# Two graph message-passing layers with residual layer normalisation on node features

A Trainium2 kernel in raw Bass, and a series of changes to it. Each change is traced through the code, then its result is given.

The edges are cut into `S` tiles of `EP * CH` = 2000, and a flag `near_i` chooses between a windowed path and a gather path for both layers. On the windowed path PE, ACT and DVE run `run_steps`, working on different steps of the same pipeline while Pool gathers source rows into four slots of `gath` by the indices in `idx_now`. PE turns rows, applies the weights and scatters through one-hot matrices into PSUM; ACT moves PSUM to SBUF; DVE splits values into bf16 and fp16 parts and applies the reflections. Between the two passes `node_update` forms the normalised node rows, and the table of them is stored to DRAM for the second pass. Apart from each engine's program order, all order comes from explicit semaphores, among them counted signals between engines, and `Chain` links that make DVE wait for its own previous result.

## The inputs

The reference program's inputs, by name, type and shape:

~~~text
x: float32 [3125, 16]
src: int32 [100000]
dst: int32 [100000]
edge_attr_8: float32 [100000, 8]
node_vec1: float32 [3125, 1]
L0_gnn_W_msg_tp: float32 [16, 8, 16]
L0_gnn_W_msg_lin: float32 [16, 16]
L0_gnn_W_upd_tp: float32 [16, 16, 16]
L0_gnn_W_upd_lin: float32 [16, 16]
L1_gnn_W1: float32 [64, 32]
L1_gnn_b1: float32 [64]
L1_gnn_W2: float32 [16, 64]
L1_gnn_b2: float32 [16]
~~~

## The kernel

This version passes the check below. Parts that the changes do not touch are left out, as marked.

~~~python
from contextlib import ExitStack
import concourse.bass as bass
from concourse import mybir
ALU = mybir.AluOpType
ACT = mybir.ActivationFunctionType
F32 = mybir.dt.float32
BF16 = mybir.dt.bfloat16
F16 = mybir.dt.float16
I16 = mybir.dt.int16
I32 = mybir.dt.int32
AX = mybir.AxisListType.X
EP = 125
CH = 16
Q = 4
QC = CH // Q
P = 128
NB = 5
NA = 5
BLOCKS = NA * NB
WIN = 2
PADB = 32
LEAD = 6
STEPS = 4
PARTS = 3
PARTS2 = 2
Z_SCALE = 2.0 ** 13
NORM_EPS = 1e-5
DEG_FLOOR = 1e-5
UNIT_FLOOR = 1e-12
def bcast(ap, shape):
    return ap.broadcast_to(list(shape))
class Chain:
    def __init__(self, eng, sem, per_step=0):
        self.eng, self.sem, self.per, self.base, self.k = eng, sem, per_step, 0, 0
    def step(self, s):
        assert self.k in (0, self.per)
        self.base, self.k = s * self.per, 0
    def link(self, ins, between=None):
        self.k += 1
        ins.then_inc(self.sem, 1)
        if between is not None:
            between()
        self.eng.wait_ge(self.sem, self.base + self.k)
# ... lines 44 to 56 left out
def run_steps(eng, tiles, step, depth):
    for t in range(LEAD):
        step(t, t)
    with eng.Fori(LEAD, tiles - STEPS + 1, STEPS) as i:
        for u in range(STEPS):
            step(i + u, LEAD + u)
    for t in range(tiles, tiles + depth):
        step(t, t)
def landed(s, k, dmas, slots=2):
    return s * (16 // slots * dmas) + (16 - 16 // slots * k) * dmas
def live(t, j, tiles):
    return -1 if isinstance(t, int) and not 0 <= t - j < tiles else 0
def early(s, n):
    return isinstance(s, int) and s < n
def gnn_resnorm_kernel(nc, x, src, dst, dst_flat, edge_attr, w_msg_tp, w_msg_lin, w_upd_tp, w_upd_lin,
                       w1_t, b1, w2_t, b2, out):
    N, D = x.shape
    E = dst_flat.shape[0]
    DE = edge_attr.shape[2] // CH
    HID = b1.shape[0]
    S = E // (EP * CH)
    C = S * CH
    FULLB, TAIL = N // P, N % P
    KM = D * DE
    MW = PARTS * D + 2
    TE = EP * CH
    RW = 2 * D
    HALF = CH // 2
    UPD = (BLOCKS + 1) // 2
    GW = NA * MW
    XW = PARTS * D
    YW = PARTS2 * D
    YG = NA * YW
    NT = NB * P
    assert S * EP * CH == E and S % 2 == 0 and (S - LEAD) % STEPS == 0 and KM == P and BLOCKS * P >= N and 2 * HID == P
    with ExitStack() as ctx:
        def sb(name, shape, dt=F32):
            return ctx.enter_context(nc.sbuf_tensor(name, shape, dt))
        def ps(name, shape):
            return ctx.enter_context(nc.psum_tensor(name, shape, F32))
        def sem(name):
            return ctx.enter_context(nc.semaphore(name))
        table_s = nc.dram_tensor("table_s", (BLOCKS * P, 2 * D), F32, kind="Internal").ap()
        dst16 = nc.dram_tensor("dst16", (E,), I16, kind="Internal").ap()
        table_d = nc.dram_tensor("table_d", (BLOCKS * P, 2 * D), F32, kind="Internal").ap()
# ... lines 102 to 105 left out
        iota_n = sb("iota_n", [P, NT], I16)
        iota_p = sb("iota_p", [P, 1], I32)
        part_id = sb("part_id", [P, 1])
        ident = sb("ident", [P, P])
# ... lines 110 to 112 left out
        bd_msg = sb("bd_msg", [P, P])
        bd_upd = sb("bd_upd", [P, P])
        w1 = sb("w1", [P, 2, 2 * HID])
        w2 = sb("w2", [2 * HID, 2 * D])
        bias1 = sb("bias1", [2 * HID, 1])
        bias2 = sb("bias2", [PARTS, CH, 2, D])
        bias2_parts = sb("bias2_parts", [PARTS, CH, 2, D], BF16)
        ones_parts = sb("ones_parts", [PARTS, P], BF16)
        past_row = sb("past_row", [PARTS, 1])
        idx = [sb("src_idx", [EP, C], I32), sb("dst_idx", [EP, C], I32)]
        idx_now = sb("idx_now", [EP, 4, 2, CH], I32)
        within = [sb("src_within", [EP, C]), sb("dst_within", [EP, C])]
        within_win = within[1][:].bitcast(I16).rearrange("p (c t) -> p c t", t=2)
        TEP = TE + 4
        near_or_span = sb("near_or_span", [P, 2 * WIN * TEP], BF16)
        hot_t = near_or_span[:].rearrange("p (k w e) -> p k w e", k=2, w=WIN)
        in_span = [sb("src_in_span", [EP, C, NA, 2], BF16)[:],
                   near_or_span[0:EP, 0:C * NA * 2].rearrange("p (c a t) -> p c a t", a=NA, t=2)]
        xn = sb("xn", [P, BLOCKS, D])
# ... lines 132 to 135 left out
        tmp = sb("tmp", [P, BLOCKS, D])
        tmp2 = sb("tmp2", [P, BLOCKS, D])
        stat = sb("stat", [P, BLOCKS])
        root = sb("root", [P, BLOCKS])
# ... lines 140 to 271 left out
        table_out = sem("table_out")
        rows2_in = [sem("rows2_in0"), sem("rows2_in1")]
        xt_pe = sem("xt_pe")
        xt_out = sem("xt_out")
        h_pe = sem("h_pe")
        h_out = sem("h_out")
        v_pe = sem("v_pe")
        v_out = sem("v_out")
        msg2_made = sem("msg2_made")
        house_chain = sem("house_chain")
        split2_chain = sem("split2_chain")
        prod2_made = sem("prod2_made")
        hot2_made = sem("hot2_made")
        hot2_used = sem("hot2_used")
        prod2_used = sem("prod2_used")
        acc2_zero = sem("acc2_zero")
        acc2_done = sem("acc2_done")
        sums2_out = sem("sums2_out")
        out_ready = sem("out_ready")
        out_stored = sem("out_stored")
        x_lo = x[0:FULLB * P, :].rearrange("(h p) d -> p h d", p=P)
        out_lo = out[0:FULLB * P, :].rearrange("(h p) d -> p h d", p=P)
        N_WEIGHT_DMAS = 2 + 2 * 8 + 3 * 2 + 3 * 2
        block = ctx.enter_context(nc.Block())
        @block.sync
        def _(sp):
            sp.dma_start(idx[0][:], src).then_inc(idx_in, 16)
            sp.dma_start(idx[1][:], dst).then_inc(idx_in, 16)
            sp.dma_start(dst_int, dst_flat.rearrange("(p k) -> p k", p=EP)).then_inc(idx_in, 16)
            def load_attr(s, k):
                sp.dma_start(attr[:, k].rearrange("p c j -> p (c j)"),
                             edge_attr[bass.ds(s, 1)].rearrange("o p f -> (o p) f")).then_inc(attr_in[k], 16)
            load_attr(0, 0)
            load_attr(1, 1)
            sp.wait_ge(consts_ready, 1)
            sp.dma_start(xn[:, 0:FULLB, :], x_lo).then_inc(nodes_in, 16)
# ... lines 308 to 326 left out
            def load_dst(s, k, landed_in):
                sp.dma_start(dst_all[:, k, :],
                             bcast(dst16.rearrange("(s e) -> s e", s=S)[bass.ds(s, 1), :], (P, TE))).then_inc(landed_in[k], 16)
            sp.wait_ge(near_known, 1)
            is_near = sp.value_load(near_i[0:1, 0:1], min_val=0, max_val=1)
# ... lines 332 to 362 left out
        def _(pool):
            nc.gpsimd.iota(iota_n[:], [[1, NT]], base=0, channel_multiplier=0).then_inc(iota_made, 1)
            nc.gpsimd.iota(iota_p[:], [[0, 1]], base=0, channel_multiplier=1).then_inc(iota_made, 1)
            nc.gpsimd.iota(block_start[:], [[P, BLOCKS - 1]], base=P, channel_multiplier=0).then_inc(iota_made, 1)
            pool.wait_ge(idx_in, 48)
            def hold(signal, count):
                pool.wait_ge(signal, count)
                pool.sem_inc(pool_held, 1)
            def gather(rows, table, which, k, c, signal):
                nc.gpsimd.indirect_dma_start(
                    rows, None, table, bass.IndirectOffsetOnAxis(ap=idx_now[:, k, which, c:c + 1], axis=0)
                ).then_inc(signal, 16)
            def place_indices(which, s, k, copied, count):
                nc.gpsimd.tensor_copy(idx_now[:, k, which, :],
                                      idx[which][:, bass.ds(s * CH, CH)]).then_inc(copied, 1)
                hold(copied, count)
            def first_rows(s, k):
                if not early(s, 2):
                    hold(outer_made, s - 1)
                place_indices(1, s, k, idx_placed, s + 1)
                for c in range(CH):
                    gather(xj[:, k, c, :], x, 1, k, c, rows_in[k])
            def second_rows(s, k):
                if not early(s, 2):
                    hold(msg2_made, s - 1)
                place_indices(0, s, k, idx2_placed, s * 2 + 1)
                place_indices(1, s, k, idx2_placed, s * 2 + 2)
                for c in range(CH):
                    gather(gath[:, k, c, 0:2, :].rearrange("p a d -> p (a d)"), table_s, 0, k, c, rows2_in[k])
                    gather(gath[:, k, c, 2:4, :].rearrange("p a d -> p (a d)"), table_d, 1, k, c, rows2_in[k])
            def source_rows(s, r):
                if not early(s, 4):
                    hold(msg2_made, s - 3)
                place_indices(0, s, r, idx2_placed, s + 1)
                for c in range(CH):
                    gather(gath[:, r, c, 0:2, :].rearrange("p a d -> p (a d)"), table_s, 0, r, c, near_rows[r])
            pool.wait_ge(near_known, 1)
            is_near = pool.value_load(near_i[0:1, 0:1], min_val=0, max_val=1)
            with pool.If(is_near == 1):
                pool.wait_ge(table_out, 16)
                for s in range(LEAD):
                    source_rows(s, s % 4)
                with pool.Fori(LEAD, S - STEPS + 1, STEPS) as i:
                    for u in range(STEPS):
                        source_rows(i + u, (LEAD + u) % 4)
            with pool.Else():
                first_rows(0, 0)
                first_rows(1, 1)
                with pool.Fori(2, S - 1, 2) as i:
                    first_rows(i, 0)
                    first_rows(i + 1, 1)
                pool.wait_ge(table_out, 32)
                second_rows(0, 0)
                second_rows(1, 1)
                with pool.Fori(2, S - 1, 2) as i:
                    second_rows(i, 0)
                    second_rows(i + 1, 1)
        @block.tensor
        def _(pe):
            T = nc.tensor
            def clear_acc(done):
                for bank in range(3):
                    ins = T.matmul(acc[:, bank, :], zeros[:, 0:P], zeros[:], start=True, stop=False,
                                   skip_group_check=True)
                ins.then_inc(done, 1)
# ... lines 428 to 437 left out
            def turn(s, k, q):
# ... lines 439 to 445 left out
                ins.then_inc(turned_pe, 1)
            def messages(s, k, q, slot):
                pe.wait_ge(turned_out, s * Q + q + 1)
                if q == 0 and not early(s, 1 + slot):
                    pe.wait_ge(msg_made, s - slot)
                for j in range(QC):
                    c = q * QC + j
# ... lines 453 to 495 left out
            def near_first(t, r):
                def turn_if(q):
                    if 0 <= live(t, 2, S):
                        turn(t - 2, (r - 2) % 2, q)
                def msg_if(q):
                    if 0 <= live(t, 2, S):
                        messages(t - 2, (r - 2) % 2, q, 0)
                def pick_if(half):
                    if 0 <= live(t, 0, S):
                        pick(t, r % 2, half, (mm[:, 1, :], vv)[half], hot_t_made, win_tab_made,
                             picked_out, picked_pe)
                def add_if(first, last):
                    if 0 <= live(t, 4, S):
                        add_sources(t - 4, (r - 4) % 2, range(first, last), hots, prod, prod_made, hots_made, scattered)
# ... lines 510 to 526 left out
                add_if(13, 16)
            def layer_rows(s, slot, q, banks, arrived):
                if q == 0:
                    arrived()
# ... lines 531 to 558 left out
            def near_second(t, r):
                s = t - 2
                def arrived():
                    pe.wait_ge(near_rows[(r - 2) % 4], landed(s, (r - 2) % 4, CH, 4))
                    pe.wait_ge(picked2_out, s + 1)
                def rows_if(q):
                    if 0 <= live(t, 2, S):
                        layer_rows(s, (r - 2) % 4, q, 1, arrived)
                def hidden_if(q):
                    if 0 <= live(t, 2, S):
                        hidden(s, q, 1)
                def vectors_if(q):
                    if 0 <= live(t, 2, S):
                        vectors(s, q)
                def pick_if(half):
                    if 0 <= live(t, 0, S):
                        pick_sum(t, r % 2, half)
                def add(first, last):
                    if live(t, 4, S) < 0:
                        return
                    s4, k4 = t - 4, (r - 4) % 2
                    add_sources(s4, k4, range(first, last), hots2, prod2, prod2_made, hots2_made, None)
                    if first == 0 and not early(s4, 1):
                        pe.wait_ge(wtile_out, s4)
                    for c in range(first, last):
                        for w in range(WIN):
                            ins = T.matmul(mm[:, 1, w * YW:(w + 1) * YW], win_hot[:, k4, c, w * P:(w + 1) * P],
                                           parts2[:, k4, 1, c, :], start=(c == 0 and w == 0),
                                           stop=False, skip_group_check=True)
                    if last == CH:
                        ins.then_inc(scattered2, 1)
                rows_if(0)
                add(0, 2)
                hidden_if(0)
                rows_if(1)
                add(2, 4)
                vectors_if(0)
                hidden_if(1)
                rows_if(2)
                add(4, 6)
                vectors_if(1)
                hidden_if(2)
                rows_if(3)
                add(6, 8)
                vectors_if(2)
                hidden_if(3)
                add(8, 10)
                vectors_if(3)
                add(10, 12)
                pick_if(0)
                add(12, 14)
                pick_if(1)
                add(14, 16)
# ... lines 612 to 633 left out
                def arrived():
                    pe.wait_ge(rows2_in[k], landed(s, k, 2 * CH))
# ... lines 636 to 687 left out
            def node_update():
                turn_and_apply(agg, bd_msg, 1, 1)
                pe.wait_ge(node_dve, 2)
                upd_turn(0)
                for n in range(1, UPD):
                    upd_turn(n)
                    upd_apply(n - 1)
                upd_apply(UPD - 1)
                turn_and_apply(aggl, bd_upd, 3, UPD + 3)
                pe.wait_ge(sums_out, 3)
                clear_acc(acc2_zero)
            def mark(done):
                T.matmul(vv[0:2, 0:2], zeros[:, 0:2], zeros[:, 0:2], start=True, stop=True).then_inc(done, 1)
# ... lines 701 to 723 left out
        def _(act):
            A = nc.scalar
            def copy_turned(s, q):
                act.wait_ge(turned_pe, s * Q + q + 1)
                if not (early(s, 1) and q < 2):
                    act.wait_ge(msg_pe, s * Q + q - 1)
                A.activation(outer_t[:, q % 2, 0:QC * EP], tp[:, q % 2, 0:QC * EP], ACT.Copy).then_inc(turned_out, 1)
            def out_messages(s, k, slot):
                act.wait_ge(msg_pe, s * Q + Q)
                if not early(s, 2):
                    act.wait_ge(part_made, s - 1)
                A.activation(msg[:, k].rearrange("p c t d -> p (c t d)")[:, 0:CH * D],
                             mm[0:EP, k * slot, 0:CH * D], ACT.Silu,
# ... lines 737 to 744 left out
            def near_first(t, r):
# ... lines 746 to 760 left out
                if 0 <= live(t, 0, S):
                    act.wait_ge(hot_t_made, WIN * (t + 1))
                    for w in range(WIN):
                        if not (early(t, 1) and w == 0):
                            act.wait_ge(counted, WIN * t + w)
                        A.activation(count_junk, hot_t[:, r % 2, w, 0:TE], ACT.Copy,
                                     accum_out=counts[:, bass.ds(t, 1), w]).then_inc(counted, 1)
            def copy_rows(s, q, banks):
                act.wait_ge(xt_pe, s * Q + q + 1)
# ... lines 770 to 772 left out
            def relu(s, q, banks):
                act.wait_ge(h_pe, s * Q + q + 1)
                if not (early(s, 1) and q < 2):
                    act.wait_ge(v_pe, s * Q + q - 1)
                A.activation(h[:, q % 2, 0:QC * EP], mm[:, q % banks, 0:QC * EP], ACT.Relu,
                             bias=bias1[:, 0:1]).then_inc(h_out, 1)
            def copy_vectors(s, k):
                act.wait_ge(v_pe, (s + 1) * Q)
                if not early(s, 2):
                    act.wait_ge(msg2_made, s - 1)
                A.activation(v[:, k].rearrange("p c t d -> p (c t d)"), vv[0:EP, :], ACT.Copy).then_inc(v_out, 1)
                A.activation(vsq[:, k].rearrange("p c t d -> p (c t d)"), vv[0:EP, :], ACT.Square).then_inc(v_out, 1)
            def near_second(t, r):
                if 0 <= live(t, 0, S):
                    place_window(t, r % 2, PARTS * RW, picked2_pe, t - 1, win_tab2_made)
                if 0 <= live(t, 2, S):
                    for q in range(Q):
                        copy_rows(t - 2, q, 1)
                        relu(t - 2, q, 1)
                    copy_vectors(t - 2, (r - 2) % 2)
                if 0 <= live(t, 0, S):
                    act.wait_ge(picked2_pe, t + 1)
                    if not early(t, 4):
                        act.wait_ge(msg2_made, t - 3)
                    A.activation(gath[:, r % 4, :, 2:4, :], tp[0:EP, 1, 0:CH * RW].rearrange("p (c f d) -> p c f d", c=CH, f=2),
                                 ACT.Copy).then_inc(picked2_out, 1)
                if 0 <= live(t, 4, S):
                    act.wait_ge(scattered2, t - 4 + 1)
                    if not early(t - 4, 1):
                        act.wait_ge(wsum_added, t - 4)
                    A.activation(wtile[:], mm[:, 1, 0:WIN * YW], ACT.Copy, scale=1.0 / Z_SCALE).then_inc(wtile_out, 1)
            def front2(s, k):
                copy_rows(s, 0, 2)
# ... lines 806 to 813 left out
            def out_messages_two(s, k):
                for q in range(Q):
                    copy_turned(s, q)
                out_messages(s, k, 1)
            def none(s, k):
                pass
            def copy_sums(done, out_sem, scale=1.0):
                act.wait_ge(done, 1)
                for bank in range(3):
                    A.activation(sums[:, bank, :], acc[:, bank, :], ACT.Copy, scale=scale).then_inc(out_sem, 1)
            def give_root(value):
                A.activation(root[:], value[:], ACT.Sqrt).then_inc(root_given, 1)
            def node_update():
                act.wait_ge(node_dve, 1)
                give_root(deg)
                act.wait_ge(node_pe, 1)
                A.activation(turned[:, 0, :], tp[:, 0, :], ACT.Copy).then_inc(node_act, 1)
                for n in range(UPD):
                    act.wait_ge(node_pe, 3 + (0 if n == 0 else 2 * n - 1))
                    if n >= 2:
                        act.wait_ge(node_pe, 3 + 2 * (n - 1))
                    w = min(4, 2 * (BLOCKS - 2 * n)) * P
                    A.activation(turned[:, n % 2, 0:w], tp[:, n % 2, 0:w], ACT.Copy).then_inc(node_act, 1)
                act.wait_ge(node_pe, 2 + 2 * UPD)
                A.activation(aggl[:, 0:BLOCKS, :].rearrange("p b d -> p (b d)"), mm[:, 1, 0:BLOCKS * D], ACT.Silu,
                             scale=float(D * D) ** -0.5).then_inc(node_act, 1)
                act.wait_ge(node_pe, 3 + 2 * UPD)
                A.activation(turned[:, 0, :], tp[:, 0, :], ACT.Copy).then_inc(node_act, 1)
                act.wait_ge(root_asked, 1)
                give_root(stat)
            act.wait_ge(near_known, 1)
            is_near = act.value_load(near_i[0:1, 0:1], min_val=0, max_val=1)
            with act.If(is_near == 1):
                act.wait_ge(tab_made, 1)
                run_steps(act, S, near_first, 2)
                copy_sums(acc_done, sums_out)
                act.wait_ge(cnt_pe, 1)
                A.activation(counts_t[:], tp[0:S * WIN, 1, 0:P], ACT.Copy).then_inc(cnt_out, 1)
                node_update()
                act.wait_ge(tab_made, 2)
                run_steps(act, S, near_second, 4)
                copy_sums(acc2_done, sums2_out, 1.0 / Z_SCALE)
# ... lines 856 to 864 left out
        def _(dve):
            V = nc.vector
            ch = Chain(dve, setup)
            link = ch.link
            V.memset(zeros[:], 0.0)
            V.memset(xn[:], 0.0)
            V.memset(agg[:], 0.0)
            V.memset(aggl[:], 0.0)
            V.memset(bd_msg[:], 0.0)
            V.memset(bd_upd[:], 0.0)
            V.memset(w1[:], 0.0)
            V.memset(w2[:], 0.0)
            V.memset(ones_row[:], 1.0)
            V.memset(ones_parts[:], 1.0)
            V.memset(rows_tab[:], 0.0)
            link(V.memset(parts, 1.0))
            dve.wait_ge(iota_made, 3)
            link(V.tensor_copy(part_id[:], iota_p[:]))
            link(V.tensor_scalar(ident[:], iota_n[:, 0:P], part_id[:, 0:1], None, ALU.is_equal))
            V.tensor_scalar(part_id[:], part_id[:], 1.0, None, ALU.mult).then_inc(consts_ready, 1)
            dve.wait_ge(consts_ready, 1)
            dve.wait_ge(idx_in, 48)
            V.tensor_copy(dst_short[:], dst_int).then_inc(dst16_made, 1)
            def place(which):
                link(V.tensor_copy(fidx, idx[which][:]))
                link(V.tensor_scalar(span, fidx, float(NT), None, ALU.is_ge))
                for a in range(2, NA):
                    link(V.scalar_tensor_tensor(out=span, in0=fidx, scalar=float(NT * a), in1=span,
                                                op0=ALU.is_ge, op1=ALU.add))
                link(V.scalar_tensor_tensor(out=within[which][:], in0=span, scalar=-float(NT), in1=fidx,
                                            op0=ALU.mult, op1=ALU.add))
                for twice in range(2):
                    ins = V.tensor_tensor(in_span[which][:, :, :, twice],
                                          bcast(iota_n[0:EP, 0:NA].unsqueeze(1), (EP, C, NA)),
                                          bcast(span.unsqueeze(2), (EP, C, NA)), ALU.is_equal)
                link(ins)
            link(V.tensor_copy(fidx, idx[1][:]))
            tiles_of = fidx.rearrange("p (s c) -> p s c", c=CH)
            link(V.tensor_reduce(ends[:, 0, :], tiles_of, AX, ALU.min))
            link(V.tensor_reduce(ends[:, 1, :], tiles_of, AX, ALU.max))
            V.tensor_scalar(ends[:, 1, :], ends[:, 1, :], -1.0, None, ALU.mult).then_inc(ends_dve, 1)
            dve.wait_ge(ends_pe, 1)
            V.tensor_reduce(end_col[:], tp[0:2 * S, 0, 0:EP], AX, ALU.min).then_inc(ends_dve, 1)
# ... lines 908 to 913 left out
            link(V.scalar_tensor_tensor(out=near_row[:], in0=base[:], scalar=float(P), in1=end_row[:, 1, :],
                                        op0=ALU.mult, op1=ALU.add))
            link(V.tensor_scalar(near_row[:], near_row[:], -float(WIN * P), None, ALU.is_gt))
            link(V.tensor_reduce(near[:], near_row[:], AX, ALU.min))
            for w in range(WIN):
                ins = V.tensor_scalar(base_row[:, :, w], base[:], float(w), None, ALU.add)
            ins.then_inc(ends_dve, 1)
            dve.wait_ge(ends_dve, 3)
            V.tensor_copy(near_i[:], near[:]).then_inc(near_known, 1)
            dve.wait_ge(ends_pe, 3)
            link(V.tensor_scalar(window[:].rearrange("p s w -> p (s w)"), mm[:, 0, 0:S * WIN], float(P), None,
                                 ALU.mult))
            for twice in range(2):
                ins = V.tensor_tensor(within_win[:, :, twice].rearrange("p (s c) -> p s c", c=CH), tiles_of,
                                      bcast(window[0:EP, :, 0].unsqueeze(2), (EP, S, CH)), ALU.subtract)
            link(ins)
            link(V.tensor_scalar(window[:].rearrange("p s w -> p (s w)"), window[:].rearrange("p s w -> p (s w)"),
                                 part_id[:, 0:1], None, ALU.add))
            link(V.tensor_copy(base_col[:], mm[0:S * WIN, 1, 0:1]))
            link(V.tensor_scalar(select[:], iota_n[0:S * WIN, 0:BLOCKS], base_col[:, 0:1], None, ALU.is_equal))
            place(0)
            schain = Chain(dve, split_chain, 4)
            wchain = Chain(dve, split2_chain, 3)
            nch = Chain(dve, node_chain)
            nl = nch.link
            def split_messages(s, k, more=None):
                schain.step(s)
                dve.wait_ge(msg_made, s + 1)
                m = msg[:, k].rearrange("p c t d -> p (c t d)")[:, 0:CH * D].rearrange("p (c d) -> p c d", c=CH)
                rst = rest.rearrange("p c t d -> p (c t d)")[:, 0:CH * D].rearrange("p (c d) -> p c d", c=CH)
                if not early(s, 1):
                    dve.wait_ge(prod_made, s)
                schain.link(V.tensor_copy(parts[:, :, 0:D], m), more)
                schain.link(V.tensor_tensor(rst, m, parts[:, :, 0:D], ALU.subtract), more)
                schain.link(V.tensor_copy(parts[:, :, D:2 * D], rst), more)
                schain.link(V.tensor_tensor(rst, rst, parts[:, :, D:2 * D], ALU.subtract), more)
                V.tensor_copy(parts[:, :, 2 * D:3 * D], rst).then_inc(part_made, 1)
                if more is not None:
                    more()
                dve.wait_ge(part_made, s + 1)
            def spread(target, which, s, source, width):
                full = (EP, CH, NA, width // 2, 2)
                return V.tensor_tensor(
                    target.rearrange("p c a (m t) -> p c a m t", t=2),
                    bcast(source.rearrange("p c (m t) -> p c m t", t=2).unsqueeze(2), full),
                    bcast(in_span[which][:, bass.ds(s * CH, CH), :, :].unsqueeze(3), full), ALU.mult)
            def make_outer(s, k):
                if not early(s, 2):
# ... lines 962 to 964 left out
            def turned_onehots(s, k, arrived, picked, count, made):
                dve.wait_ge(arrived[k], landed(s, k, 1))
                if not early(s, 2):
                    dve.wait_ge(picked, count)
                    if made is hot_t_made:
                        dve.wait_ge(counted, WIN * (s - 1))
                for w in range(WIN):
                    V.tensor_scalar(hot_t[:, k, w, 0:TE], dst_all[:, k, :], window[:, bass.ds(s, 1), w], None,
                                    ALU.is_equal).then_inc(made, 1)
            class onehots_between:
                def __init__(self, s, k, onehot):
                    self.s, self.k, self.onehot, self.c = s, k, onehot, 0
                def __call__(self):
                    if self.c < CH - 1:
                        self.emit()
                def emit(self):
                    self.c += 1
                    return V.tensor_scalar(self.onehot[:, self.k, self.c - 1, :], iota_n[0:EP, :],
                                           within[0][:, bass.ds(self.s * CH + self.c - 1, 1)], None, ALU.is_equal)
                def rest(self, made):
                    while self.c < CH:
                        ins = self.emit()
                    ins.then_inc(made, 1)
            xchain = Chain(dve, xj_chain, 1)
            def near_first(t, r):
# ... lines 990 to 1003 left out
                if 0 <= live(t, 3, S):
                    s, k = t - 3, (r - 3) % 2
                    if not early(s, 2):
                        dve.wait_ge(scattered, s - 1)
                    more = onehots_between(s, k, hots)
                    split_messages(s, k, more)
                    spread(prod[:, k], 0, s, parts, MW).then_inc(prod_made, 1)
                    more.rest(hots_made)
            full = (EP, CH, 2, D)
            hchain = Chain(dve, house_chain, 12)
            def reflect(s, k, slot, more):
                hchain.step(s)
                def lk(ins):
                    hchain.link(ins, more)
                z = gath[:, slot][:, :, 0:4:3, :]
                m = msg[:, k]
                vk = v[:, k]
                lk(V.tensor_reduce(rnorm[:], vsq[:, k], AX, ALU.add))
                lk(V.tensor_scalar(rnorm[:], rnorm[:], UNIT_FLOOR ** 2, 0.5, ALU.max, ALU.mult))
                lk(V.reciprocal(rnorm[:], rnorm[:]))
                lk(V.tensor_tensor(sq, vk, z, ALU.mult))
                lk(V.tensor_reduce(scal[:], sq, AX, ALU.add))
                lk(V.tensor_tensor(scal[:], scal[:], rnorm[:], ALU.mult))
                lk(V.tensor_tensor(sq, vk, bcast(scal[:].unsqueeze(3), full), ALU.mult))
                lk(V.tensor_tensor(t1, z, sq, ALU.subtract))
                for w in range(2):
                    ins = V.tensor_tensor(sq[:, :, w, :], vk[:, :, w, :], t1[:, :, 1 - w, :], ALU.mult)
                lk(ins)
                lk(V.tensor_reduce(scal[:], sq, AX, ALU.add))
                lk(V.tensor_tensor(scal[:], scal[:], rnorm[:], ALU.mult))
                lk(V.tensor_tensor(sq, vk, bcast(scal[:].unsqueeze(3), full), ALU.mult))
                for w in range(2):
                    ins = V.tensor_tensor(m[:, :, w, :], t1[:, :, 1 - w, :], sq[:, :, w, :], ALU.subtract)
                ins.then_inc(msg2_made, 1)
                if more is not None:
                    more()
                dve.wait_ge(msg2_made, s + 1)
            def split_both(s, k, more):
                wchain.step(s)
                def lk(ins):
                    wchain.link(ins, more)
                m = msg[:, k]
                def part(i):
                    return parts2[:, k, :, :, i * D:(i + 1) * D].rearrange("p w c d -> p c w d")
                lk(V.tensor_copy(part(0), m))
                lk(V.tensor_tensor(rest, m, part(0), ALU.subtract))
                lk(V.tensor_copy(part(1), rest))
            def near_second(t, r):
                if 0 <= live(t, 0, S):
                    turned_onehots(t, r % 2, dst2_in, picked2_pe, t - 1, hot_t2_made)
                if 0 <= live(t, 5, S):
                    s = t - 5
                    dve.wait_ge(wtile_out, s + 1)
                    first = dve.value_load(base_i[0:1, bass.ds(s, 1)], min_val=0, max_val=BLOCKS - 1)
                    there = wsum[:, bass.ds(first, WIN), :]
                    V.tensor_tensor(there, there, wtile[:].rearrange("p (w m) -> p w m", w=WIN),
                                    ALU.add).then_inc(wsum_added, 1)
                if 0 <= live(t, 3, S):
                    s, k, slot = t - 3, (r - 3) % 2, (r - 3) % 4
                    if not early(s, 2):
                        dve.wait_ge(scattered2, s - 1)
                    V.tensor_tensor(win_hot[:, k].rearrange("p c (n t) -> p c n t", t=2),
                                    bcast(iota_n[0:EP, 0:WIN * P].rearrange("p (n t) -> p n t", t=2).unsqueeze(1),
                                          (EP, CH, WIN * P // 2, 2)),
                                    bcast(within_win[:, bass.ds(s * CH, CH), :].unsqueeze(2), (EP, CH, WIN * P // 2, 2)),
                                    ALU.is_equal)
                    dve.wait_ge(near_rows[slot], landed(s, slot, CH, 4))
                    dve.wait_ge(picked2_out, s + 1)
                    dve.wait_ge(v_out, 2 * (s + 1))
                    more = onehots_between(s, k, hots2)
                    reflect(s, k, slot, more)
                    split_both(s, k, more)
                    spread(prod2[:, k], 0, s, parts2[:, k, 0], YW).then_inc(prod2_made, 1)
                    more.rest(hots2_made)
            def front(s, k):
                dve.wait_ge(attr_in[k], landed(s, k, 1))
                dve.wait_ge(rows_in[k], landed(s, k, CH))
                make_outer(s, k)
            def back(s, k):
                split_messages(s, k)
                if not early(s, 2):
                    dve.wait_ge(hot_used, (s - 1) * CH)
                spread(prod[:, k], 0, s, parts, MW).then_inc(prod_made, 1)
                for c in range(CH):
                    if not (early(s, 1) and c < 4):
# ... lines 1089 to 1093 left out
            def nothing(s, k):
                pass
# ... lines 1096 to 1125 left out
            def layernorm(values, scratch, target, turn):
                nl(V.tensor_reduce(stat[:], values[:], AX, ALU.add))
                nl(V.tensor_scalar(stat[:], stat[:], 1.0 / D, None, ALU.mult))
                nl(V.tensor_tensor(values[:], values[:], bcast(stat[:].unsqueeze(2), b3), ALU.subtract))
                nl(V.tensor_tensor(scratch[:], values[:], values[:], ALU.mult))
                nl(V.tensor_reduce(stat[:], scratch[:], AX, ALU.add))
                V.tensor_scalar(stat[:], stat[:], 1.0 / D, NORM_EPS, ALU.mult, ALU.add).then_inc(root_asked, 1)
                dve.wait_ge(root_asked, turn - 1)
                inverse_root(stat[:], inv[:], turn)
                nl(V.tensor_tensor(target, values[:], bcast(inv[:].unsqueeze(2), b3), ALU.mult))
            def make_table(source, col):
                tab = rows_tab[:, 0:BLOCKS]
                nl(V.tensor_copy(tab[:, :, 0, col:col + D], source))
                nl(V.tensor_tensor(tmp2[:], source, tab[:, :, 0, col:col + D], ALU.subtract))
                nl(V.tensor_copy(tab[:, :, 1, col:col + D], tmp2[:]))
                nl(V.tensor_tensor(tmp2[:], tmp2[:], tab[:, :, 1, col:col + D], ALU.subtract))
                nl(V.tensor_copy(tab[:, :, 2, col:col + D], tmp2[:]))
            def node_update(in_degree):
                dve.wait_ge(weights_in, 16 * N_WEIGHT_DMAS)
                for i in range(1, PARTS):
                    nl(V.tensor_copy(bias2_parts[:], bias2[:]))
                    nl(V.tensor_scalar(past_row[:], part_id[0:PARTS, :], float(i), -1.0, ALU.is_ge, ALU.mult))
                    nl(V.scalar_tensor_tensor(out=bias2[:], in0=bias2_parts[:], scalar=past_row[:, 0:1], in1=bias2[:],
                                              op0=ALU.mult, op1=ALU.add))
                nl(V.tensor_copy(bias2_parts[:], bias2[:]))
                dve.wait_ge(sums_out, 3)
                sum_parts(agg, MW, PARTS)
                for b in range(NB):
                    cols = sums[:, b // 2, (b % 2) * GW:(b % 2 + 1) * GW].rearrange("p (a m) -> p a m", a=NA)
                    nl(V.tensor_tensor(deg[:, b:BLOCKS:NB].unsqueeze(2), cols[:, :, PARTS * D:PARTS * D + 1],
                                       in_degree(b), ALU.add))
                V.tensor_scalar(deg[:], deg[:], DEG_FLOOR, None, ALU.max).then_inc(node_dve, 1)
                dve.wait_ge(node_dve, 1)
                inverse_root(deg[:], dis[:], 1)
                dve.wait_ge(node_pe, 2)
                nl(V.tensor_scalar(aggl[:].rearrange("p b d -> p (b d)"), mm[:, 0, :], float(D) ** -0.5, None,
                                   ALU.mult))
                V.tensor_tensor(nouter, bcast(xn[:].unsqueeze(3), (P, BLOCKS, D, D)),
                                bcast(aggl[:, 0:BLOCKS, :].unsqueeze(2), (P, BLOCKS, D, D)),
                                ALU.mult).then_inc(node_dve, 1)
                dve.wait_ge(node_act, 2 + UPD)
                V.tensor_copy(stat[:], deg[:]).then_inc(node_dve, 1)
                dve.wait_ge(node_pe, 4 + 2 * UPD)
                nl(V.tensor_scalar(tmp[:].rearrange("p b d -> p (b d)"), mm[:, 0, 0:BLOCKS * D], float(D) ** -0.5,
                                   None, ALU.mult))
                nl(V.scalar_tensor_tensor(out=tmp[:], in0=xn[:], scalar=2.0, in1=tmp[:], op0=ALU.mult, op1=ALU.add))
                layernorm(tmp, tmp2, x1[:], 2)
                nl(V.tensor_copy(xz[:, :, D:2 * D], x1[:]))
                nl(V.scalar_tensor_tensor(out=xz[:, :, 0:D], in0=x1[:], scalar=Z_SCALE,
                                          in1=bcast(dis[:].unsqueeze(2), b3), op0=ALU.mult, op1=ALU.mult))
                V.tensor_copy(xz[:, :, 2 * D:3 * D], xz[:, :, 0:D]).then_inc(table_ready, 1)
            def finish(extra):
                dve.wait_ge(sums2_out, 3)
                sum_parts(tmp2, YW, PARTS2)
                if extra:
                    for i in range(PARTS2):
                        nl(V.tensor_tensor(tmp2[:], tmp2[:], wsum[:, 0:BLOCKS, i * D:(i + 1) * D], ALU.add))
                nl(V.tensor_tensor(tmp2[:], tmp2[:], bcast(dis[:].unsqueeze(2), b3), ALU.mult))
                nl(V.tensor_tensor(tmp2[:], tmp2[:], x1[:], ALU.add))
                nl(V.tensor_scalar(tmp2[:], tmp2[:], 0.0, None, ALU.max))
                nl(V.tensor_tensor(tmp[:], tmp2[:], x1[:], ALU.add))
                layernorm(tmp, tmp2, tmp[:], 3)
                V.tensor_copy(stat[:], deg[:]).then_inc(out_ready, 1)
            is_near = dve.value_load(near_i[0:1, 0:1], min_val=0, max_val=1)
            dve.wait_ge(nodes_in, 32)
            with dve.If(is_near == 1):
                V.memset(hot_t[:, :, :, TE:TEP], 0.0)
                tab = rows_tab[:].rearrange("p b t r -> p b (t r)")[:, 0:BLOCKS]
                nl(V.tensor_copy(tab[:, :, 0:D], xn[:]))
                nl(V.tensor_tensor(tmp2[:], xn[:], tab[:, :, 0:D], ALU.subtract))
                nl(V.tensor_copy(tab[:, :, D:2 * D], tmp2[:]))
                nl(V.tensor_tensor(tmp2[:], tmp2[:], tab[:, :, D:2 * D], ALU.subtract))
                V.tensor_copy(tab[:, :, 2 * D:3 * D], tmp2[:]).then_inc(tab_made, 1)
                run_steps(dve, S, near_first, 3)
                dve.wait_ge(counted, WIN * S)
                V.memset(wsum[:], 0.0).then_inc(cnt_out, 1)
                dve.wait_ge(cnt_out, 2)
                dve.wait_ge(cnt_pe, 2)
                node_update(lambda b: tp[:, 1, b:BLOCKS:NB].unsqueeze(2))
                make_table(x1[:], 0)
                make_table(xz[:, :, 0:D], D)
                V.tensor_copy(stat[:], deg[:]).then_inc(tab_made, 1)
                run_steps(dve, S, near_second, 5)
                finish(True)
# ... lines 1210 to 1216 left out
_INS = [("x", "x"), ("src", "src"), ("dst", "dst"), ("dst", "dst_flat"), ("edge_attr_8", "edge_attr"),
# ... lines 1218 to 1220 left out
def kernel(**inputs):
# ... lines 1222 to 1226 left out
    for given, name in _INS:
# ... lines 1228 to 1236 left out
        args.append(nc.dram_tensor(name, a.shape, mybir.dt.from_np(a.dtype), kind="ExternalInput").ap())
    shape = inputs["x"].shape
    args.append(nc.dram_tensor("out", shape, F32, kind="ExternalOutput").ap())
# ... lines 1240 to 1243 left out
~~~

## The check

Each version is built for the chip and then run in the instruction-level simulator with its race detector on. The run must end, and the outputs must be finite and agree with the reference within bounds. A version can fail by a data race (a PSUM bank conflict among them), a semaphore race, a deadlock, NaN or inf, wrong values, a read of memory that it has not written, or a refusal by the build. The simulator fills memory that was never written with NaN and refuses most reads of bytes that still belong to an earlier tile.

## Change 1, to the kernel above

~~~diff
--- before.py
+++ after.py
@@ -1138,8 +1138,7 @@
                 nl(V.tensor_copy(tab[:, :, 0, col:col + D], source))
                 nl(V.tensor_tensor(tmp2[:], source, tab[:, :, 0, col:col + D], ALU.subtract))
                 nl(V.tensor_copy(tab[:, :, 1, col:col + D], tmp2[:]))
-                nl(V.tensor_tensor(tmp2[:], tmp2[:], tab[:, :, 1, col:col + D], ALU.subtract))
-                nl(V.tensor_copy(tab[:, :, 2, col:col + D], tmp2[:]))
+                nl(V.tensor_tensor(tab[:, :, 2, col:col + D], tmp2[:], tab[:, :, 1, col:col + D], ALU.subtract))
             def node_update(in_degree):
                 dve.wait_ge(weights_in, 16 * N_WEIGHT_DMAS)
                 for i in range(1, PARTS):
@@ -1194,8 +1193,7 @@
                 nl(V.tensor_copy(tab[:, :, 0:D], xn[:]))
                 nl(V.tensor_tensor(tmp2[:], xn[:], tab[:, :, 0:D], ALU.subtract))
                 nl(V.tensor_copy(tab[:, :, D:2 * D], tmp2[:]))
-                nl(V.tensor_tensor(tmp2[:], tmp2[:], tab[:, :, D:2 * D], ALU.subtract))
-                V.tensor_copy(tab[:, :, 2 * D:3 * D], tmp2[:]).then_inc(tab_made, 1)
+                V.tensor_tensor(tab[:, :, 2 * D:3 * D], tmp2[:], tab[:, :, D:2 * D], ALU.subtract).then_inc(tab_made, 1)
                 run_steps(dve, S, near_first, 3)
                 dve.wait_ge(counted, WIN * S)
                 V.memset(wsum[:], 0.0).then_inc(cnt_out, 1)
~~~

The third part of each row in `rows_tab`, in `make_table` and ahead of `near_first`, is now written directly by the subtraction, without the pass through `tmp2` and a copy. Two things are to be checked: whether the subtraction's direct write to `rows_tab` gives the value that the copy gave, and whether the waits through `node_chain` and `tab_made` still cover every write their readers need.

`tmp2` is declared `sb("tmp2", [P, BLOCKS, D])`, so it is F32. The old pair stored the fp32 difference there, and only the copy converted it to the type of `rows_tab`. The Trainium skill's page "VectorE: DVE Perf Modes" gives the engine's arithmetic as fp32 internally, so the new instruction forms the same difference from the same two operands and converts it once, on its write. Output and input columns stay apart: part 2 against part 1, `2 * D:3 * D` against `D:2 * D`. The remainder no longer kept in `tmp2` has no reader in the lines printed: `layernorm` and the next `make_table` write `tmp2` first, and `finish` begins with `sum_parts` forming its sums there.

`link` adds one to `k`, attaches one increment and waits for `base + k`, so four links per `make_table` in place of five keep count and wait equal. Parts 0 and 1 are waited for before the last subtraction. Ahead of `near_first` that subtraction carries the `tab_made` increment itself, and ACT waits for 1. After both `make_table` calls every write is linked before the copy of `stat` raises `tab_made` to 2, ACT's second wait.

Verdict: it passes the check.

Result: the version passed the check.

## Change 2, on top of change 1

~~~diff
--- before.py
+++ after.py
@@ -119,7 +119,7 @@
         bias2_parts = sb("bias2_parts", [PARTS, CH, 2, D], BF16)
         ones_parts = sb("ones_parts", [PARTS, P], BF16)
         past_row = sb("past_row", [PARTS, 1])
-        idx = [sb("src_idx", [EP, C], I32), sb("dst_idx", [EP, C], I32)]
+        idx = [sb("src_idx", [EP, C + CH], I32), sb("dst_idx", [EP, C], I32)]
         idx_now = sb("idx_now", [EP, 4, 2, CH], I32)
         within = [sb("src_within", [EP, C]), sb("dst_within", [EP, C])]
         within_win = within[1][:].bitcast(I16).rearrange("p (c t) -> p c t", t=2)
@@ -278,6 +278,8 @@
         v_pe = sem("v_pe")
         v_out = sem("v_out")
         msg2_made = sem("msg2_made")
+        rows_read = sem("rows_read")
+        sources_placed = sem("sources_placed")
         house_chain = sem("house_chain")
         split2_chain = sem("split2_chain")
         prod2_made = sem("prod2_made")
@@ -295,7 +297,7 @@
         block = ctx.enter_context(nc.Block())
         @block.sync
         def _(sp):
-            sp.dma_start(idx[0][:], src).then_inc(idx_in, 16)
+            sp.dma_start(idx[0][:, 0:C], src).then_inc(idx_in, 16)
             sp.dma_start(idx[1][:], dst).then_inc(idx_in, 16)
             sp.dma_start(dst_int, dst_flat.rearrange("(p k) -> p k", p=EP)).then_inc(idx_in, 16)
             def load_attr(s, k):
@@ -399,6 +401,7 @@
             pool.wait_ge(near_known, 1)
             is_near = pool.value_load(near_i[0:1, 0:1], min_val=0, max_val=1)
             with pool.If(is_near == 1):
+                pool.wait_ge(sources_placed, 1)
                 pool.wait_ge(table_out, 16)
                 for s in range(LEAD):
                     source_rows(s, s % 4)
@@ -793,7 +796,7 @@
                 if 0 <= live(t, 0, S):
                     act.wait_ge(picked2_pe, t + 1)
                     if not early(t, 4):
-                        act.wait_ge(msg2_made, t - 3)
+                        act.wait_ge(rows_read, t - 3)
                     A.activation(gath[:, r % 4, :, 2:4, :], tp[0:EP, 1, 0:CH * RW].rearrange("p (c f d) -> p c f d", c=CH, f=2),
                                  ACT.Copy).then_inc(picked2_out, 1)
                 if 0 <= live(t, 4, S):
@@ -876,6 +879,7 @@
             V.memset(w2[:], 0.0)
             V.memset(ones_row[:], 1.0)
             V.memset(ones_parts[:], 1.0)
+            V.memset(idx[0][:, C:C + CH], 0)
             V.memset(rows_tab[:], 0.0)
             link(V.memset(parts, 1.0))
             dve.wait_ge(iota_made, 3)
@@ -886,7 +890,7 @@
             dve.wait_ge(idx_in, 48)
             V.tensor_copy(dst_short[:], dst_int).then_inc(dst16_made, 1)
             def place(which):
-                link(V.tensor_copy(fidx, idx[which][:]))
+                link(V.tensor_copy(fidx, idx[which][:, 0:C]))
                 link(V.tensor_scalar(span, fidx, float(NT), None, ALU.is_ge))
                 for a in range(2, NA):
                     link(V.scalar_tensor_tensor(out=span, in0=fidx, scalar=float(NT * a), in1=span,
@@ -932,8 +936,8 @@
             link(V.tensor_copy(base_col[:], mm[0:S * WIN, 1, 0:1]))
             link(V.tensor_scalar(select[:], iota_n[0:S * WIN, 0:BLOCKS], base_col[:, 0:1], None, ALU.is_equal))
             place(0)
-            schain = Chain(dve, split_chain, 4)
-            wchain = Chain(dve, split2_chain, 3)
+            schain = Chain(dve, split_chain, 3)
+            wchain = Chain(dve, split2_chain, 2)
             nch = Chain(dve, node_chain)
             nl = nch.link
             def split_messages(s, k, more=None):
@@ -946,8 +950,7 @@
                 schain.link(V.tensor_copy(parts[:, :, 0:D], m), more)
                 schain.link(V.tensor_tensor(rst, m, parts[:, :, 0:D], ALU.subtract), more)
                 schain.link(V.tensor_copy(parts[:, :, D:2 * D], rst), more)
-                schain.link(V.tensor_tensor(rst, rst, parts[:, :, D:2 * D], ALU.subtract), more)
-                V.tensor_copy(parts[:, :, 2 * D:3 * D], rst).then_inc(part_made, 1)
+                V.tensor_tensor(parts[:, :, 2 * D:3 * D], rst, parts[:, :, D:2 * D], ALU.subtract).then_inc(part_made, 1)
                 if more is not None:
                     more()
                 dve.wait_ge(part_made, s + 1)
@@ -1010,7 +1013,7 @@
                     spread(prod[:, k], 0, s, parts, MW).then_inc(prod_made, 1)
                     more.rest(hots_made)
             full = (EP, CH, 2, D)
-            hchain = Chain(dve, house_chain, 12)
+            hchain = Chain(dve, house_chain, 11)
             def reflect(s, k, slot, more):
                 hchain.step(s)
                 def lk(ins):
@@ -1025,7 +1028,12 @@
                 lk(V.tensor_reduce(scal[:], sq, AX, ALU.add))
                 lk(V.tensor_tensor(scal[:], scal[:], rnorm[:], ALU.mult))
                 lk(V.tensor_tensor(sq, vk, bcast(scal[:].unsqueeze(3), full), ALU.mult))
-                lk(V.tensor_tensor(t1, z, sq, ALU.subtract))
+                V.tensor_tensor(t1, z, sq, ALU.subtract).then_inc(rows_read, 1)
+                if more is not None:
+                    more()
+                dve.wait_ge(rows_read, s + 1)
+                if more is not None and not (isinstance(s, int) and s + 4 >= S):
+                    V.tensor_copy(idx_now[:, slot, 0, :], idx[0][:, bass.ds((s + 4) * CH, CH)]).then_inc(sources_placed, 1)
                 for w in range(2):
                     ins = V.tensor_tensor(sq[:, :, w, :], vk[:, :, w, :], t1[:, :, 1 - w, :], ALU.mult)
                 lk(ins)
@@ -1046,8 +1054,7 @@
                 def part(i):
                     return parts2[:, k, :, :, i * D:(i + 1) * D].rearrange("p w c d -> p c w d")
                 lk(V.tensor_copy(part(0), m))
-                lk(V.tensor_tensor(rest, m, part(0), ALU.subtract))
-                lk(V.tensor_copy(part(1), rest))
+                lk(V.tensor_tensor(part(1), m, part(0), ALU.subtract))
             def near_second(t, r):
                 if 0 <= live(t, 0, S):
                     turned_onehots(t, r % 2, dst2_in, picked2_pe, t - 1, hot_t2_made)
@@ -1195,6 +1202,8 @@
                 nl(V.tensor_copy(tab[:, :, D:2 * D], tmp2[:]))
                 V.tensor_tensor(tab[:, :, 2 * D:3 * D], tmp2[:], tab[:, :, D:2 * D], ALU.subtract).then_inc(tab_made, 1)
                 run_steps(dve, S, near_first, 3)
+                V.tensor_copy(idx_now[:, :, 0, :],
+                              idx[0][:, 0:4 * CH].rearrange("p (k c) -> p k c", k=4)).then_inc(sources_placed, 1)
                 dve.wait_ge(counted, WIN * S)
                 V.memset(wsum[:], 0.0).then_inc(cnt_out, 1)
                 dve.wait_ge(cnt_out, 2)
~~~

DVE now also fills source slots of `idx_now` ahead, `rows_read` releases ACT's refill of `gath`, and two subtractions write their part directly. Two things are to be checked: whether DVE's writes to `idx_now` are ordered against Pool's `place_indices` and gathers on the same slot, and whether `rows_read` at `t - 3` follows the last read of the `gath` half that ACT overwrites.

DVE's copy in step `s` puts the indices of step `s + 4` into `idx_now[:, slot, 0, :]`. Before `reflect` stands `dve.wait_ge(near_rows[slot], landed(s, slot, CH, 4))`; for `s` = 0 that is 256, all 16 gathers of 16, so the old indices are used up. Pool rewrites the slot for `s + 4` after `hold(msg2_made, s - 3)`, which asks for `s + 1`. That increment follows the copy with four `house_chain` waits between. The first fill is met by `pool.wait_ge(sources_placed, 1)`. At `s = S - 4` the copy reads columns `C:C + CH`, which the memset zeroed.

ACT at `t` refills the slot of step `t - 4`. `rows_read` rises on `t1 = z - sq`, the last use of `z`, so `t - 3` covers that step. DVE had waited for `v_out` at `2 * (s + 1)`, which ACT raises after waiting for `xt_pe` on all four quarters. Links in the chains number 3, 2 and 11, as declared.

Verdict: it passes the check.

Result: the version passed the check.

## Change 3, on top of change 2

~~~diff
--- before.py
+++ after.py
@@ -386,7 +386,7 @@
                     gather(xj[:, k, c, :], x, 1, k, c, rows_in[k])
             def second_rows(s, k):
                 if not early(s, 2):
-                    hold(msg2_made, s - 1)
+                    hold(rows_read, s - 1)
                 place_indices(0, s, k, idx2_placed, s * 2 + 1)
                 place_indices(1, s, k, idx2_placed, s * 2 + 2)
                 for c in range(CH):
@@ -394,8 +394,7 @@
                     gather(gath[:, k, c, 2:4, :].rearrange("p a d -> p (a d)"), table_d, 1, k, c, rows2_in[k])
             def source_rows(s, r):
                 if not early(s, 4):
-                    hold(msg2_made, s - 3)
-                place_indices(0, s, r, idx2_placed, s + 1)
+                    hold(sources_placed, s - 2)
                 for c in range(CH):
                     gather(gath[:, r, c, 0:2, :].rearrange("p a d -> p (a d)"), table_s, 0, r, c, near_rows[r])
             pool.wait_ge(near_known, 1)
~~~

Pool's `source_rows` relies on DVE's index copies and holds on `sources_placed`, while `second_rows` holds on `rows_read` in place of `msg2_made`. Two things are to be checked: whether `sources_placed` at `s - 2` is reached only after slot `r` of `idx_now` is filled and its `gath` rows are read, and whether `rows_read` at `s - 1` follows the last read of `gath` slot `k`.

`sources_placed` is raised once by the fill of four slots and once per step of `reflect` up to step `S - 4`. Steps 0 to 3 are covered by `pool.wait_ge(sources_placed, 1)`, which stays. Step 4 holds for 2, the copy made in step 0; in general `s - 2` is reached by step `s - 4`, which copies columns from `s * CH` into slot `s % 4`. That copy follows the wait for `near_rows`, 256 for step 0, so the 16 gathers of the slot have used their indices, and `dve.wait_ge(rows_read, s + 1)`, so the subtraction into `t1` has read `z`; the `v_out` wait before `reflect` covers PE's reads of the slot. Each hold looks back four steps, so Pool and DVE close no circle; Pool's largest need, `S - 3`, lies under the `S - 2` that DVE supplies.

In `second_rows`, slot `k` last held step `s - 2`, and `rows_read` at `s - 1` counts steps 0 to `s - 2`. The increment is on `t1 = z - sq`; nothing later in `reflect` names `z`. Its `v` comes out of PE's work on the same rows, taken in after `rows2_in[k]` had landed, 512 for 32 gathers in step 0, so both index rows of the slot are free too.

Verdict: it passes the check.

Result: the version passed the check.
